# A change to a kernel

A Trainium2 kernel in Tile. Each change is traced through the code before it is run; then its result is given, and at the end why.

## The inputs

From the reference program:

~~~python
kernel_name = 'mk_xattn_ffn_d1_seqx_r2_db2d44'
~~~

The reference program's inputs, by name, type and shape:

~~~text
x: float32 [32, 512, 512]
ctx_1024: float32 [32, 512, 512]
L0_xattn_Wq: float32 [512, 512]
L0_xattn_bq: float32 [512]
L0_xattn_Wk: float32 [512, 512]
L0_xattn_bk: float32 [512]
L0_xattn_Wv: float32 [512, 512]
L0_xattn_bv: float32 [512]
L0_ffn_gate_weight: float32 [8, 512]
L0_ffn_ln_gamma: float32 [512]
L0_ffn_ln_beta: float32 [512]
L0_ffn_wi: float32 [8, 512, 2048]
L0_ffn_wo: float32 [8, 2048, 512]
L0_ffn_conf_w1: float32 [256, 512]
L0_ffn_conf_b1: float32 [256]
L0_ffn_conf_w2: float32 [1, 256]
L0_ffn_conf_b2: float32 [1]
L0_ffn_comp_w: float32 [1, 512]
L0_ffn_comp_b: float32 [1]
~~~

## The kernel

This version passes the check below. Parts that the changes do not touch are left out, as marked.

~~~python
import heapq
from contextlib import ExitStack
import numpy as np
import concourse.bass as bass
import concourse.tile as tile
from concourse import mybir
from concourse._compat import with_exitstack
from concourse.masks import make_identity
F32 = mybir.dt.float32
I32 = mybir.dt.int32
AF = mybir.ActivationFunctionType
ALU = mybir.AluOpType
AX = mybir.AxisListType
P = 128
B, S, D = 32, 512, 512
E, I = 8, 2048
CAP = 1024
TC = S // P
DC = D // P
IC = I // P
EPS = 1e-5
FILTER0 = float(np.exp(4.5j * np.arctan(np.log(1e-10))).real)
UNFILLED = float(1 << 20)
def _constants():
    sig = lambda v: 1.0 / (1.0 + np.exp(-v))
    gain = (
        0.4 * (0.9 * 0.5 + 0.1 * sig(0.7))
        + 0.3 * (0.9 * 0.5 + 0.1 * sig(0.8))
        + 0.3 * (0.9 * 0.5 + 0.1 * sig(0.6))
    )
    h = S // 2
    n = np.arange(h, dtype=np.float64)
# ... lines 33 to 39 stand in the diff
            herm[0] = filt3[0].real
            herm[1:] = filt3[k[1:]] + np.conj(filt3[S - k[1:]])
        else:
            herm[:] = filt3[k] + np.conj(filt3[S - k])
        pack = lambda z: np.concatenate([z.real, z.imag], axis=1)
        f, q, i = pack(e), pack(e * herm), pack(e)
        if c == 0:
            alt = 1.0 - 2.0 * (n % 2)
            f[:, P] = i[:, P] = alt
            q[:, P] = alt * filt3[h].real
# ... lines 50 to 57 stand in the diff
    beta = 2 * 1 + 1 - 2 * 1.5
    wave = 1.0 + 0.1 * np.sin(alpha * lam) * np.cos(-2.0 * lam + beta * lam**2)
    wave = wave.reshape(TC, P).T
    f = lambda a: np.ascontiguousarray(a, dtype=np.float32)
    return {"fwd": f(fwd), "fwdq": f(fwdq), "inv": f(inv), "wave": f(wave)}, float(gain)
def _bc(ap, shape):
    return ap.to_broadcast(shape)
@with_exitstack
def tile_xattn_ffn(ctx: ExitStack, tc: tile.TileContext, a: dict, gain: float):
    nc = tc.nc
    n_tok = B * S
    n_slot = E * CAP
    const = ctx.enter_context(tc.tile_pool(name="const", bufs=1))
    dram = ctx.enter_context(tc.tile_pool(name="dram", bufs=1, space=bass.MemoryType.DRAM))
    tokbuf = dram.tile([n_tok, D], F32, name="tokbuf")
# ... lines 73 to 79 left out
    marks = attention_and_routing(tc, a, gain, ident, gamma, beta, tokbuf, meta)
    experts(tc, a, ident, gamma, beta, tokbuf, meta, marks)
class Timeline:
    def __init__(self):
        self.heap, self.count = [], 0
    def at(self, t, f, *args):
        heapq.heappush(self.heap, (t, self.count, f, args))
        self.count += 1
    def steps(self, t, dt, gen):
        def step():
            for _ in gen:
                yield dt
        self.at(t, step)
    def run(self):
        while self.heap:
            t, _, f, args = heapq.heappop(self.heap)
# ... lines 96 to 100 left out
def in_order(tc, first):
    last = {}
# ... lines 103 to 110 left out
        last[ins.engine] = ins.name
def rsqrt(nc, pool, x, n, name, most, tag):
    y = pool.tile([P, n], F32, tag=f"rs_y{tag}", bufs=1 + (tag == "n"), name=f"rs_{name}", padded_shape=[P, most])
    bits = pool.tile([P, n], I32, tag=f"rs_i{tag}", bufs=1 + (tag == "n"), name=f"rsi_{name}", padded_shape=[P, most])
# ... lines 115 to 118 left out
    t = pool.tile([P, n], F32, tag=f"rs_t{tag}", bufs=1 + (tag == "n"), name=f"rst_{name}", padded_shape=[P, most])
    for _ in range(3):
# ... lines 121 to 126 left out
def exp(nc, pool, x, n, name, most):
    tile1 = lambda tag, dt: pool.tile([P, n], dt, tag=tag, name=f"{tag}_{name}", padded_shape=[P, most], bufs=1)
    ki, k, r, e, two = (
        tile1(t, d) for t, d in (("ex_i", I32), ("ex_k", F32), ("ex_r", F32), ("ex_e", F32), ("ex_2", I32))
    )
    nc.vector.tensor_scalar(ki, x, float(1 / np.log(2)), None, ALU.mult)
# ... lines 133 to 135 left out
    hi = 0.693359375
    nc.vector.scalar_tensor_tensor(r, k, -hi, x, ALU.mult, ALU.add)
    yield e
    nc.vector.scalar_tensor_tensor(r, k, float(hi - np.log(2)), r, ALU.mult, ALU.add)
    yield e
    c = 1 / np.cumprod(np.arange(1.0, 10.0))
# ... lines 142 to 146 left out
    nc.vector.tensor_scalar(two, k, float(1 << 23), float(127 << 23), ALU.mult, ALU.add)
    yield e
    nc.vector.scalar_tensor_tensor(e, e, 1.0, two.bitcast(F32), ALU.add, ALU.mult)
    yield e
def attention_and_routing(tc, a, gain, ident, gamma, beta, tokbuf, meta):
    nc = tc.nc
    x_in, ctx_in = a["x"], a["ctx"]
    H = TC // 2
    HS = S // 2
    L = P + 1
    Q = P // DC
# ... lines 158 to 165 stand in the diff
        pool = lambda name, bufs, **kw: es.enter_context(tc.tile_pool(name=name, bufs=bufs, **kw))
        foldp = pool("foldp", 1)
        inp = pool("inp", 1)
        xsp = pool("xsp", 1)
        fwdp = pool("fwdp", 1)
        fp = pool("fp", 1)
# ... lines 172 to 174 left out
        wp = pool("tables", 1)
        yp = pool("yp", 1)
        resp = pool("resp", 2)
        tokp = pool("tokp", 1)
        xzp = pool("xzp", 2)
        nyp = pool("nyp", 2)
        sm = pool("sm", 2)
        dr = pool("dr", 2, space=bass.MemoryType.DRAM)
        ps_f = pool("ps_f", 2, space=bass.MemoryType.PSUM)
        ps_p = pool("ps_p", 2, space=bass.MemoryType.PSUM)
        ps_t = pool("ps_t", 1, space=bass.MemoryType.PSUM)
        ps_s = pool("ps_s", 1, space=bass.MemoryType.PSUM)
# ... lines 187 to 199 stand in the diff
        gate = wp.tile([P, DC, Q], F32, name="gate")
        four = wp.tile([P, E], F32, name="four")
        ones = wp.tile([P, P], F32, name="ones")
        tri = wp.tile([P, P], F32, name="tri")
        iota8 = wp.tile([P, TC, E], F32, name="iota8")
        iota8m = wp.tile([P, TC, E], F32, name="iota8m")
        itok = wp.tile([P, TC], F32, name="itok")
        empty = wp.tile([P, E * CAP // P, 2], I32, name="empty")
        before = [None] * (B + 1)
        def load_weight(n):
            p, tag = {"k": (resp, "r"), "v": (resp, "r"), "q": (tokp, "tok")}[n]
            plain[n] = p.tile([P, DC, D], F32, tag=tag, name=f"w{n}_plain")
            nc.sync.dma_start(plain[n], rows(a[f"w{n}"]))
        def turn_weight(n, h, copy):
            copy(
                wt[n][:, :, h * HS : (h + 1) * HS].rearrange("p c (f j) -> p c f j", j=2),
                plain[n].rearrange("p c (j h f) -> p c h f j", j=2, h=2)[:, :, h],
            )
        def offsets():
            plain = prodp.tile([1, 3, D], F32, tag="pb", name="bias_plain")
            for i, n in enumerate("qkv"):
                nc.scalar.dma_start(plain[:, i, :], a[f"b{n}"])
            yield 7.5
            t = prodp.tile([1, 3, 4, HS], F32, tag="pa", name="bias_blocks")
            for i, n in enumerate("qkv"):
# ... lines 225 to 234 stand in the diff
            nc.vector.memset(ones, 1.0)
            nc.vector.memset(empty[:, :, 0], int(UNFILLED))
            nc.vector.memset(empty[:, :, 1], 0)
            nc.gpsimd.affine_select(
                tri, ones, pattern=[[1, P]], compare_op=ALU.is_gt, fill=0.0, base=0, channel_multiplier=-1
            )
            for t, pattern, by in ((iota8, [[0, TC], [1, E]], 0), (itok, [[P, TC]], 1)):
                nc.gpsimd.iota(
                    t, pattern=pattern, base=0, channel_multiplier=by, allow_small_or_imprecise_dtypes=True
                )
            tt(four, ident[:, 0:E], ident[:, Q : Q + E], ALU.add)
            for c in range(2, DC):
                tt(four, four, ident[:, c * Q : c * Q + E], ALU.add)
            nc.vector.tensor_scalar(iota8m, iota8, float(-E), None, ALU.add)
            before[0] = sm.tile([P, TC + 1, E], F32, tag="before", name="before_0", bufs=2)
            nc.vector.memset(before[0][:, 0, :], 0.0)
        def load_stats(b):
            w[b]["xs"] = xsp.tile([P, TC, D], F32, tag="xs", name=f"xs_{b}")
            nc.sync.dma_start(w[b]["xs"], tok_rows(x_in[b]))
        def stats(b, t0, t1):
            def sums(t):
                if t == 0:
                    w[b]["total"] = sm.tile([P, TC], F32, tag="total", name=f"total_{b}")
                x = w[b]["xs"][:, t, :]
                nc.scalar.activation(x, x, AF.Identity, accum_out=w[b]["total"][:, t : t + 1])
            def squares(t):
                x = w[b]["xs"][:, t, :]
                nc.scalar.activation(
                    x, x, AF.Square, bias=nmean[:, b, t : t + 1], accum_out=vsum[:, b, t : t + 1]
                )
            for t in range(TC):
                at(t0 + 0.62 * t, sums, t)
                at(t1 + 0.72 * t, squares, t)
            at(t0 + 2.6, lambda: nc.scalar.activation(nmean[:, b, :], w[b]["total"], AF.Copy, scale=-1.0 / D))
        def factors(b0, b1):
            n = (b1 - b0) * TC
            most = 8 * TC
            flat = lambda ap: ap[:, b0:b1, :].rearrange("p b t -> p (b t)")
            tile1 = lambda tag: sm.tile([P, n], F32, tag=tag, name=f"{tag}_{b0}", padded_shape=[P, most], bufs=1)
            v, nm = flat(vsum), flat(nmean)
            arg = sm.tile([P, 2 * n], F32, tag="fa", name=f"fa_{b0}", padded_shape=[P, 2 * most], bufs=1)
            nc.vector.tensor_scalar(arg[:, 0:n], v, 1.0 / D, EPS, ALU.mult, ALU.add)
# ... lines 277 to 279 left out
            for r in rsqrt(nc, sm, arg, 2 * n, f"f{b0}", 2 * most, "f"):
# ... lines 281 to 287 left out
            for s in exp(nc, sm, s0, n, f"{b0}", most):
# ... lines 289 to 294 left out
            for _ in range(10):
# ... lines 296 to 303 left out
            shape = [P, b1 - b0, TC]
            tt(fac[:, b0:b1, :], s.rearrange("p (b t) -> p b t", t=TC), _bc(wave.unsqueeze(1), shape), ALU.mult)
            yield
            tt(flat(off), flat(fac), nm, ALU.mult)
            yield
# ... lines 309 to 319 stand in the diff
                x, x, AF.Identity, bias=off[:, b, t : t + 1], scale=fac[:, b, t : t + 1]
            )
        def forward(b, src, table, tag, t):
            def mm(dc):
# ... lines 324 to 339 stand in the diff
            key = "ps", n, c
            blk = lambda: w[b]["blk", c][:, i]
            def mm(ri):
                if ri == 0:
                    w[b][key] = ps_p.tile([P, 2, D], F32, tag="psp", name=f"pp_{n}_{b}_{c}")
                for dc in range(DC):
                    lo = (c * 2 + ri) * P
                    nc.tensor.matmul(
                        w[b][key][:, ri, :], w[b][f][:, dc, lo : lo + P], wt[n][:, dc, :],
                        start=(dc == 0), stop=(dc == DC - 1),
                    )
            def nyquist():
                if "ny" not in w[b]:
                    w[b]["ny"] = nyp.tile([1, 3, D], F32, tag="ny", name=f"ny_{b}", bufs=1)
                nc.scalar.copy(w[b]["ny"][:, i, :], w[b][key][0:1, 1, :])
            def no_imaginary():
                row = w[b][key][0:1, 1, :]
                nc.scalar.activation(row, row, AF.Copy, scale=0.0)
            def halves():
                w[b]["xz", n, c] = xzp.tile([P, 2, HS], F32, tag="xz", name=f"xz_{n}_{b}_{c}")
                nc.scalar.copy(w[b]["xz", n, c][:, ::-1, :], w[b][key][:, :, HS:])
            def block(part, op):
                if ("blk", c) not in w[b]:
                    w[b]["blk", c] = blkp.tile(
                        [P, 3, 4, 2 * (P if c else L)], F32, tag=f"blk{c}", name=f"blk{c}_{b}"
                    )
                tt(blk()[:, part, 0 : 2 * P], w[b][key][:, :, 0:HS], w[b]["xz", n, c], op)
            at(t0, mm, 0)
            at(t1, mm, 1)
            done = t1 + 3.45
# ... lines 370 to 373 left out
            at(t_blk, block, slice(0, 4, 3), ALU.subtract)
            at(t_blk + 0.6, block, slice(1, 3), ALU.add)
        def nyquist_lanes(b, lo, hi, t, t_blk):
            n = hi - lo
            def out():
                w[b]["nyid", lo] = dr.tile([n, D], F32, tag=f"nyid{n}", name=f"nyid_{b}_{lo}")
                nc.sync.dma_start(
                    w[b]["nyid", lo].rearrange("n d -> (n d)").unsqueeze(0),
                    w[b]["ny"][:, lo:hi, :].rearrange("o n d -> o (n d)"),
                )
            def back():
                w[b]["nyi", lo] = nyp.tile([P, n, 2, 2], F32, tag="nyi", name=f"nyi_{b}_{lo}", padded_shape=[P, 3, 2, 2])
                with nc.allow_non_contiguous_dma(reason="one row"):
                    nc.sync.dma_start(
                        w[b]["nyi", lo], w[b]["nyid", lo].rearrange("n (h f j) -> f n h j", h=2, j=2)
                    )
            def offset():
                nc.gpsimd.dma_start(
                    w[b]["blk", 0][0:1, lo:hi, :, 0 : 2 * P], bias[lo:hi].unsqueeze(0), accum_op=ALU.add
                )
            def spread():
                lane = w[b]["nyi", lo]
                b5 = w[b]["blk", 0][:, lo:hi].rearrange("p n (r q) x -> p n r q x", r=2)[:, :, :, :, 2 * P :]
                nc.gpsimd.tensor_copy(b5[:, :, :, 0, :], lane)
                nc.gpsimd.tensor_copy(b5[:, :, 0, 1, :], lane[:, :, 0, :])
                nc.gpsimd.tensor_scalar(b5[:, :, 1, 1, :], lane[:, :, 1, :], -1.0, None, ALU.mult)
            at(t, out)
            at(t + 2.1, back)
            at(t_blk, offset)
            at(t + 4.6, spread)
        def matrix_product(b, c, second):
# ... lines 405 to 418 left out
            for g in range(2):
                for ri in range(2):
# ... lines 421 to 428 left out
                    else:
                        out = ab[ri][:, g].rearrange("p r (k j) -> p r k j", j=2)
# ... lines 431 to 435 left out
            tt(pa[:, :, 0], pa[:, :, 0], pb[:, :, 1], ALU.subtract)
# ... lines 437 to 439 left out
            o = blkp.tile([P, 8 * L], F32, tag="prod", name=f"o_{name}", bufs=2)
# ... lines 441 to 443 left out
            tt(o4[:, :, :, 0], g4[:, 0, :, :, 0], g4[:, 1, :, :, 1], ALU.subtract)
# ... lines 445 to 447 left out
        def components(b, c):
            if c == 0:
                w[b]["y"] = yp.tile([P, 2, 2, D], F32, tag="y", name=f"y_{b}")
            o5 = w[b]["o", c].rearrange("p (r q) (f j) -> p r q j f", r=2, j=2)
            if c == 0:
                lane = w[b]["nyo"] = nyp.tile([P, 2, 2], F32, tag="nyo", name=f"nyo_{b}")
                tt(lane[:, :, 0], o5[:, 0, 0, :, P], o5[:, 0, 1, :, P], ALU.add)
                tt(lane[:, :, 1], o5[:, 1, 0, :, P], o5[:, 1, 1, :, P], ALU.subtract)
                yield
            y5 = w[b]["y"][:, c].rearrange("p r (j h f) -> p r j h f", j=2, h=2)
            main = slice(0, P)
            tt(y5[:, :, :, 0, :], o5[:, :, 0, :, main], o5[:, :, 1, :, main], ALU.add)
            yield
            tt(y5[:, 0, :, 1, :], o5[:, 1, 0, :, main], o5[:, 1, 1, :, main], ALU.subtract)
            tt(y5[:, 1, :, 1, :], o5[:, 0, 1, :, main], o5[:, 0, 0, :, main], ALU.subtract)
            yield
        def nyquist_row(b, t):
# ... lines 465 to 467 left out
            def back():
                with nc.allow_non_contiguous_dma(reason="one row"):
                    marks["row"] = nc.sync.dma_start(
                        w[b]["y"][0:1, 0, 1, :].rearrange("o (g f) -> o g f", f=P),
                        w[b]["nyod"].rearrange("f (o g) -> o g f", o=1),
# ... lines 473 to 528 stand in the diff
            st = sm.tile([P, 6], F32, tag="bnst", name=f"bn_{b}_{t}")
            nc.vector.bn_stats(st, w[b]["r"][:, t, :])
            nc.vector.bn_aggr(w[b]["mv"][:, t, :], st)
        def norms(b):
            mv = w[b]["mv"]
            arg = sm.tile([P, 2, TC], F32, tag="na", name=f"na_{b}")
            nc.vector.tensor_scalar(arg[:, 0, :], mv[:, :, 1], EPS, None, ALU.add)
            yield
            nc.vector.scalar_tensor_tensor(arg[:, 1, :], arg[:, 0, :], EPS, mv[:, :, 1], ALU.mult, ALU.add)
            yield
            for r in rsqrt(nc, sm, arg.rearrange("p a t -> p (a t)"), 2 * TC, f"n{b}", 2 * TC, "n"):
                yield
            r = r.rearrange("p (a t) -> p a t", a=2)
            w[b]["rs"] = r[:, 1, :]
            w[b]["nm"] = nm = sm.tile([P, 2, TC], F32, tag="nb", name=f"nb_{b}")
            nc.vector.scalar_tensor_tensor(
                nm, r, -1.0, _bc(mv[:, :, 0].unsqueeze(1), [P, 2, TC]), ALU.mult, ALU.mult
            )
            yield
            w[b]["one"] = one = sm.tile([P, TC], F32, tag="n1", name=f"n1_{b}")
            marks["norms"] = nc.vector.tensor_scalar(one, r[:, 0, :], 1.0, None, ALU.add)
            yield
        def token(b, t):
            if t == 0:
                w[b]["tok"] = tokp.tile([P, TC, D], F32, tag="tok", name=f"tok_{b}")
            nc.scalar.activation(
                w[b]["tok"][:, t, :], w[b]["r"][:, t, :], AF.Identity,
                bias=w[b]["nm"][:, 1, t : t + 1], scale=w[b]["rs"][:, t : t + 1],
            )
        def result(b, t):
            r = w[b]["r"][:, t, :]
            nc.scalar.activation(
                r, r, AF.Identity, bias=w[b]["nm"][:, 0, t : t + 1], scale=w[b]["one"][:, t : t + 1]
            )
        def store(b, to, n):
            marks[n, b] = nc.sync.dma_start(tok_rows(to[b * S : (b + 1) * S, :]), w[b][n])
        def transposes(b, dc, ts, psum=None):
            if "tokT" not in w[b]:
                w[b]["tokT"] = tokp.tile([P, DC, S], F32, tag="tokT", name=f"tokT_{b}")
            if ("pt", dc) not in w[b]:
                w[b]["pt", dc] = psum() if psum else ps_t.tile([P, S], F32, tag="pst", name=f"pt_{b}_{dc}")
            for t in ts:
                nc.tensor.transpose(
                    w[b]["pt", dc][:, t * P : (t + 1) * P], w[b]["tok"][:, t, dc * P : (dc + 1) * P], ident
                )
        def turned(b, dc, vector=False):
            to, ps = w[b]["tokT"][:, dc, :], w[b]["pt", dc]
# ... lines 576 to 580 left out
        def logits(b):
# ... lines 582 to 587 left out
        def shares(b):
            w[b]["lps"] = w[b]["tokT"][:, 0, :]
            nc.scalar.copy(w[b]["lps"], w[b]["lp"])
        def add_shares(b):
# ... lines 592 to 596 left out
        def choose(b):
            shape = [P, TC, E]
            tile8 = lambda n: sm.tile(shape, F32, tag=n, name=f"{n}_{b}")
            tile1 = lambda n: sm.tile([P, TC], F32, tag=n, name=f"{n}_{b}")
            bc = lambda ap: _bc(ap.unsqueeze(2), shape)
            lg = w[b]["lg"]
            mx = tile1("mx")
            nc.vector.tensor_reduce(mx, lg, AX.X, ALU.max)
            yield
            d = tile8("d")
            tt(d, lg, bc(mx), ALU.subtract)
            ex = tile8("ex")
            nc.scalar.activation(ex, d, AF.Exp)
            d8 = tile8("d8")
            yield
            nc.vector.tensor_scalar(d8, d, 0.0, float(-E), ALU.is_ge, ALU.mult)
            yield
            tt(d8, d8, iota8, ALU.add)
            yield
            w[b]["top"] = top = tile1("top")
            nc.vector.tensor_reduce(top, d8, AX.X, ALU.min)
            yield
            w[b]["hot"] = hot = tile8("hot")
            tt(hot, iota8m, bc(top), ALU.is_equal)
            yield
            for t in range(TC):
                tt(before[b][:, t + 1, :], before[b][:, t, :], hot[:, t, :], ALU.add)
                yield
            w[b]["row"] = row = sm.tile([P, TC, 2], I32, tag="row", name=f"row_{b}")
            nc.vector.tensor_scalar(row[:, :, 0], itok, float(b * S), None, ALU.add)
            yield
            den = tile1("den")
            nc.vector.tensor_reduce(den, ex, AX.X, ALU.add)
            yield
            nc.vector.reciprocal(row.bitcast(F32)[:, :, 1], den)
            yield
            nc.vector.tensor_scalar(top, top, float(E), float(CAP), ALU.add, ALU.mult)
            yield
        def ranks(b):
            w[b]["rk"] = rk = ps_s.tile([P, TC, E], F32, tag="pss", name=f"rk_{b}")
# ... lines 637 to 639 left out
        def place(b):
            hot, top = w[b]["hot"], w[b]["top"]
            tt(hot, w[b]["rk"], hot, ALU.mult)
            yield
            rank = sm.tile([P, TC], F32, tag="rank", name=f"rank_{b}")
            nc.vector.tensor_reduce(rank, hot, AX.X, ALU.add)
            yield
            tt(top, top, rank, ALU.add)
            yield
            nc.vector.tensor_scalar(rank, rank, float(CAP), UNFILLED, ALU.is_ge, ALU.mult)
            yield
            w[b]["slot"] = slot = sm.tile([P, TC], I32, tag="slot", name=f"slot_{b}")
            marks["slot"] = tt(slot, top, rank, ALU.add)
            yield
        def count(b):
            if b + 1 < B:
                before[b + 1] = sm.tile([P, TC + 1, E], F32, tag="before", name=f"before_{b + 1}", bufs=2)
                nc.vector.tensor_copy(before[b + 1][:, 0, :], before[b][:, TC, :])
        def scatter(b):
            for t in range(TC):
                nc.gpsimd.indirect_dma_start(
                    out=meta[t],
                    out_offset=bass.IndirectOffsetOnAxis(ap=w[b]["slot"][:, t : t + 1], axis=0),
                    in_=w[b]["row"][:, t, :],
                    in_offset=None,
                    bounds_check=E * CAP - 1,
                    oob_is_err=False,
                )
        pair = {}
        def two(dc):
            if dc % 2 == 0:
# ... lines 671 to 756 stand in the diff
            nyquist_row(b, o + pt[2] + 0.7)
            steps(o + pt[3], 1.05, matrix_product(b, 1, False))
            steps(o + pt[4], 1.05, matrix_product(b, 1, True))
# ... lines 760 to 825 stand in the diff
P1, P2, P3, P4, P5, P6, P7 = (0, 0), (1, 2), (6, 3), (3, 6), (4, 4), (5, 5), (2, 1)
def sums_a(nc, s):
    tt = nc.vector.tensor_tensor
    tt(s(4), s(2), s(3), ALU.add)
    tt(s(5), s(4), s(0), ALU.subtract)
    tt(s(6), s(1), s(5), ALU.subtract)
    return tt(s(2), s(0), s(2), ALU.subtract)
def sums_b(nc, s):
    tt = nc.vector.tensor_tensor
    tt(s(4), s(1), s(0), ALU.subtract)
    tt(s(5), s(3), s(4), ALU.subtract)
    tt(s(6), s(2), s(5), ALU.subtract)
    tt(s(1), s(3), s(1), ALU.subtract)
def block_product(nc, psum, temp, name, lhs, rhs, k, out=(None,) * 4, then=(None,) * 4):
    tt = nc.vector.tensor_tensor
    def product(n, which):
        to = psum.tile([P, 2, 256], F32, tag="r", name=f"r{n}_{name}")
        a, b = which
        for m in range(2):
            for i in range(k):
                nc.tensor.matmul(to[:, m, :], lhs(a, m, i), rhs(b, i), start=(i == 0), stop=(i == k - 1))
        return to
    tile = lambda tag, **kw: temp.tile([P, 2, 256], F32, tag=tag, name=f"{tag}_{name}", **kw)
    c = list(out)
    def result(i, place, x, y):
        c[i] = place if c[i] is None else c[i]
# ... lines 852 to 854 left out
    p1, u2, u3 = tile("p1"), tile("u2"), tile("u3", bufs=1)
    nc.scalar.copy(p1, product(1, P1))
    p2 = product(2, P2)
    tt(u2, product(6, P6), p1, ALU.add)
    result(0, p1, p2, p1)
# ... lines 860 to 862 left out
    result(3, tile("u4", bufs=1) if c[3] is None else None, p5, u3)
    result(2, u3, product(4, P4), u3)
    result(1, u2, product(3, P3), u2)
    return c
def experts(tc, a, ident, gamma, beta, tokbuf, meta, marks):
    nc = tc.nc
    after = lambda i: tc.issue_after(getattr(i, "ins", i))
    n_tok = B * S
    SC = CAP // P
    H = min(512, CAP)
# ... lines 873 to 875 left out
    with ExitStack() as es:
# ... lines 877 to 923 left out
        for to, src, mid, op in (
            (tid, ms[:, :, :, 0], both[:, :, :, 0], ALU.min),
            (wgt, ms.bitcast(F32)[:, :, :, 1], both.bitcast(F32)[:, :, :, 1], ALU.max),
        ):
# ... lines 928 to 945 left out
        def turn(e, half, toks):
            t = tp.tile([P, 7, 2, N], F32, tag="xt", name=f"xt_{e}_{half}")
            for dc in range(DC):
                pt = ps_x.tile([P, H], F32, tag="psx", name=f"ept_{e}_{half}_{dc}")
# ... lines 950 to 981 left out
        for e in range(E):
            for half in range(CAP // H):
                last = half == CAP // H - 1
# ... lines 985 to 1012 left out
def _build(inputs):
    import concourse.bacc as bacc
    table, gain = _constants()
# ... lines 1016 to 1038 left out
    args["out"] = nc.dram_tensor("out_0", (B * S, D), F32, kind="ExternalOutput").ap()
# ... lines 1040 to 1047 left out
~~~

## The check

Each version is built for the chip and then run in the instruction-level simulator with its race detector on. The run must end, and the outputs must be finite and agree with the reference within bounds. A version can fail by a data race, a semaphore race, a deadlock, NaN or inf, wrong values, a read of memory that it has not written, or a refusal by the build. The simulator fills memory that was never written with NaN and refuses most reads of bytes that still belong to an earlier tile. Tile gives a tile its slot at its first write; tiles of one tag take their slots in the order in which the code first writes them, while other ready work may be reordered; a deadlock over slots is found when the kernel is built.

## Change 1, to the kernel above

~~~diff
--- before.py
+++ after.py
@@ -33,7 +33,9 @@
     filt3 = np.exp(3j * 1.5 * np.arctan(np.log(np.arange(S, dtype=np.float64) + 1e-10)))
     fwd, fwdq, inv = [], [], []
     for c in range(2):
-        k = 2 * np.arange(P, dtype=np.int64) + c
+        k = 2 * np.arange(P, dtype=np.int64) + 1
+        if c == 0:
+            k = np.concatenate([4 * np.arange(P // 2, dtype=np.int64) + 2 * q for q in range(2)])
         e = np.exp(-2j * np.pi / S * ((np.arange(h)[:, None] * k[None, :]) % S))
         herm = np.zeros(P, np.complex128)
         if c == 0:
@@ -50,8 +52,12 @@
         fwd.append(f)
         fwdq.append(q)
         inv.append(i.T * (0.5 * gain * gain / S))
-    fwd, fwdq = (np.stack(a, axis=1) for a in (fwd, fwdq))
-    inv = np.stack([a.reshape(2, P, h) for a in inv]).transpose(2, 0, 1, 3)
+    def parts(even, odd):
+        even = even[0:P].reshape(P, 2, 2, P // 2).transpose(0, 2, 1, 3).reshape(P, 1, 2 * P)
+        return np.concatenate([even, odd.reshape(2, P, 2 * P).transpose(1, 0, 2)], axis=1)
+    fwd, fwdq = (parts(*a) for a in (fwd, fwdq))
+    inv = [a.reshape(2, P, h).transpose(1, 0, 2) for a in inv]
+    inv = np.concatenate([inv[0][:, :, 0:P], inv[1]], axis=2)
     m = np.arange(S, dtype=np.float64)
     lam = m / S
     alpha = float(np.clip(1.0 * (1.0 + 0.5 * (1.5 - 2.0) / 2.0), 0.1, 3.0))
@@ -158,8 +164,8 @@
     first = len(nc.cur_bb.bb.instructions)
     plan = Timeline()
     at, steps = plan.at, plan.steps
-    ROW = 66.1
-    base = [0.0] + [58.2 + ROW * b for b in range(B + 2)]
+    ROW = 61.0
+    base = [0.0] + [53.2 + ROW * b for b in range(B + 2)]
     end = base[B]
     marks = {}
     with ExitStack() as es:
@@ -187,13 +193,12 @@
         tt = nc.vector.tensor_tensor
         tok_rows = lambda ap: ap.rearrange("(t p) d -> p t d", p=P)
         rows = lambda ap: ap.rearrange("(c p) n -> p c n", p=P)
-        places = lambda ap: ap.rearrange("(t p) c f -> p c t f", p=P)
         w = [{} for _ in range(B)]
         nmean, vsum, fac, off = (wp.tile([P, B, TC], F32, name=n) for n in ("nmean", "vsum", "fac", "off"))
         wave = wp.tile([P, TC], F32, name="wave")
-        fwd = fwdp.tile([P, 2, H, 2 * P], F32, name="fwd")
-        fwdq = fwdp.tile([P, 2, H, 2 * P], F32, name="fwdq")
-        inv = wp.tile([P, 2, 2, HS], F32, name="inv")
+        fwd = fwdp.tile([P, 1 + H, 2 * P], F32, name="fwd")
+        fwdq = fwdp.tile([P, 1 + H, 2 * P], F32, name="fwdq")
+        inv = wp.tile([P, 2, P + HS], F32, name="inv")
         wt = {n: wtp.tile([P, DC, D], F32, name=f"w{n}") for n in "kvq"}
         bias = dr.tile([3, 4, HS], F32, name="bias", bufs=1)
         plain = {}
@@ -225,10 +230,10 @@
                 by = S * FILTER0 if n == "q" else S / gain
                 src = plain[:, i, :].rearrange("o (j h f) -> o h f j", h=2, j=2)
                 for k, (h, sign) in enumerate(((0, 1), (0, 1), (1, 1), (1, -1))):
-                    nc.vector.tensor_scalar(
+                    nc.gpsimd.tensor_scalar(
                         t[:, i, k, :].rearrange("o (f j) -> o f j", j=2), src[:, h], sign * by, None, ALU.mult
                     )
-                    yield 0.31
+                    yield 0.5
             nc.sync.dma_start(bias.rearrange("n k x -> (n k x)").unsqueeze(0), t.rearrange("o n k x -> o (n k x)"))
         def small_tables():
             nc.vector.memset(gate, 0.0)
@@ -309,11 +314,17 @@
         def load(b, n, src):
             w[b][n] = inp.tile([P, TC, D], F32, tag=n, name=f"{n}_{b}")
             nc.sync.dma_start(w[b][n], tok_rows(src[b]))
-        def fold(b, n, tag, c):
-            if c == 0:
+        def fold(b, n, tag, i, eng=nc.gpsimd):
+            if i == 0:
                 w[b][tag] = foldp.tile([P, 2, H, D], F32, tag=tag, name=f"{tag}_{b}")
-            src = w[b][n]
-            tt(w[b][tag][:, c], src[:, 0:H, :], src[:, H:TC, :], (ALU.add, ALU.subtract)[c])
+            src, to = w[b][n], w[b][tag]
+            out, l, r, op = (
+                (to[:, 1], src[:, 0:H, :], src[:, H:TC, :], ALU.subtract),
+                (src[:, 0:H, :], src[:, 0:H, :], src[:, H:TC, :], ALU.add),
+                (to[:, 0, 0, :], src[:, 0, :], src[:, 1, :], ALU.add),
+                (to[:, 0, 1, :], src[:, 0, :], src[:, 1, :], ALU.subtract),
+            )[i]
+            eng.tensor_tensor(out, l, r, op)
         def scale(b, t):
             x = w[b]["x"][:, t, :]
             nc.scalar.activation(
@@ -324,16 +335,21 @@
                 if dc == 0:
                     w[b][tag] = fp.tile([P, DC, S], F32, tag=tag, name=f"{tag}_{b}")
                 w[b]["ps", tag, dc] = ps = ps_f.tile([P, S], F32, tag="psf", name=f"ps_{tag}_{b}_{dc}")
-                for c in range(2):
-                    for i in range(H):
-                        nc.tensor.matmul(
-                            ps[:, c * HS : (c + 1) * HS],
-                            w[b][src][:, c, i, dc * P : (dc + 1) * P], table[:, c, i, :],
-                            start=(i == 0), stop=(i == H - 1),
-                        )
+                even = ps[:, 0:HS].rearrange("p (r q f) -> p q r f", r=2, q=2)
+                for i in range(H):
+                    nc.tensor.matmul(
+                        ps[:, HS:], w[b][src][:, 1, i, dc * P : (dc + 1) * P], table[:, 1 + i, :],
+                        start=(i == 0), stop=(i == H - 1),
+                    )
+                for q in range(2):
+                    nc.tensor.matmul(
+                        even[:, q], w[b][src][:, 0, q, dc * P : (dc + 1) * P],
+                        table[:, 0, q * P : (q + 1) * P].rearrange("p (r f) -> p r f", r=2),
+                        start=True, stop=True,
+                    )
             for dc in range(DC):
-                at(t + 1.75 * dc, mm, dc)
-                at(t + 1.75 * (dc + 1) + 0.05, lambda dc=dc: nc.scalar.copy(w[b][tag][:, dc, :], w[b]["ps", tag, dc]))
+                at(t + 1.31 * dc, mm, dc)
+                at(t + 1.31 * (dc + 1) + 0.05, lambda dc=dc: nc.scalar.copy(w[b][tag][:, dc, :], w[b]["ps", tag, dc]))
         def project(b, n, c, t0, t1, t_blk):
             i = "qkv".index(n)
             f = "qf" if n == "q" else "cf"
@@ -473,56 +489,59 @@
                     )
             at(t, out)
             at(t + 2.1, back)
-        def inverse(b, t, c, ps):
+        def inverse_even(b):
+            for q in range(2):
+                w[b]["ps", q] = ps_f.tile([P, D], F32, tag="psf", name=f"even_{b}_{q}")
+            for ri in range(2):
+                for q in range(2):
+                    k = slice(q * P // 2, (q + 1) * P // 2)
+                    nc.tensor.matmul(
+                        w[b]["ps", q], inv[k, ri, 0:P], w[b]["y"][k, 0, ri, :], start=(ri == 0), stop=(ri == 1)
+                    )
+        def second(b):
+            w[b]["r"] = resp.tile([P, TC, D], F32, tag="r", name=f"r_{b}")
+            nc.scalar.copy(w[b]["r"][:, 1, :], w[b]["ps", 1])
+        def even(b, t):
+            r = w[b]["r"]
+            tt(r[:, t, :], w[b]["ps", 0], r[:, 1, :], (ALU.add, ALU.subtract)[t])
+        def inverse_odd(b, t):
+            w[b]["ps", t] = ps = ps_f.tile([P, D], F32, tag="psf", name=f"odd_{b}_{t}")
             for ri in range(2):
                 nc.tensor.matmul(
-                    ps, inv[:, c, ri, t * P : (t + 1) * P], w[b]["y"][:, c, ri, :], start=(ri == 0), stop=(ri == 1)
-                )
-        def residual(b, t0):
-            def mm(t, c):
-                w[b]["ps", t, c] = ps = ps_f.tile([P, D], F32, tag="psf", name=f"att_{b}_{t}_{c}")
-                inverse(b, t, c, ps)
-            def odd(t):
-                w[b]["odd", t] = xzp.tile([P, D], F32, tag="odd", name=f"odd_{b}_{t}", bufs=1)
-                nc.scalar.copy(w[b]["odd", t], w[b]["ps", t, 1])
-            def half(t, h, op):
-                if t == 0 and h == 0:
-                    w[b]["r"] = resp.tile([P, TC, D], F32, tag="r", name=f"r_{b}")
-                tt(w[b]["r"][:, h * H + t, :], w[b]["ps", t, 0], w[b]["odd", t], op)
+                    ps, inv[:, ri, (1 + t) * P : (2 + t) * P], w[b]["y"][:, 1, ri, :], start=(ri == 0), stop=(ri == 1)
+                )
+        def odd(b, t, h, last=False):
+            r = w[b]["r"]
+            part = r[:, (h if last else 0) * H + t, :]
+            tt(r[:, h * H + t, :], part, w[b]["ps", t], (ALU.add, ALU.subtract)[h])
+        def add_input(b):
+            nc.gpsimd.dma_start(w[b]["r"], tok_rows(x_in[b]), accum_op=ALU.add)
+        def residual(b, t_even, t_odd, t_input):
+            at(t_even, inverse_even, b)
+            at(t_even + 1.85, second, b)
+            at(t_even + 2.55, even, b, 0)
+            at(t_even + 3.15, even, b, 1)
             for t in range(H):
-                s = t0 + 3.45 * t
-                at(s, mm, t, 1)
-                at(s + 1.75, mm, t, 0)
-                at(s + 1.8, odd, t)
-                at(s + 3.5, half, t, 0, ALU.add)
-                at(s + 4.1, half, t, 1, ALU.subtract)
-            at(t0 + 8.4, lambda: nc.gpsimd.dma_start(w[b]["r"], tok_rows(x_in[b]), accum_op=ALU.add))
-        def residual_last(b, t_even, t_odd, dt):
-            def even(t):
-                if t == 0:
-                    w[b]["even"] = ps_p.tile([P, 2, D], F32, tag="psp", name=f"even_{b}")
-                inverse(b, t, 0, w[b]["even"][:, t, :])
-            def copy(t, h):
-                if t == 0 and h == 0:
-                    w[b]["r"] = resp.tile([P, TC, D], F32, tag="r", name=f"r_{b}")
-                nc.scalar.copy(w[b]["r"][:, h * H + t, :], w[b]["even"][:, t, :])
-            def odd(t):
-                w[b]["ps", t, 1] = ps = ps_f.tile([P, D], F32, tag="psf", name=f"att_{b}_{t}")
-                inverse(b, t, 1, ps)
-            def add(t, h, op):
-                r = w[b]["r"][:, h * H + t, :]
-                tt(r, r, w[b]["ps", t, 1], op)
+                at(t_odd + 1.75 * t, inverse_odd, b, t)
+                at(t_odd + 1.75 * (t + 1) + 0.1, odd, b, t, 1)
+                at(t_odd + 1.75 * (t + 1) + 0.7, odd, b, t, 0)
+            at(t_input, add_input, b)
+        def residual_last(b, t_even, t_odd):
+            def copy(t):
+                r = w[b]["r"]
+                nc.scalar.copy(r[:, H + t, :], r[:, t, :])
+            at(t_even, inverse_even, b)
+            at(t_even + 1.85, second, b)
             for t in range(H):
-                at(t_even + 1.75 * t, even, t)
-                at(t_even + 1.75 * (t + 1) + 0.1, copy, t, 0)
-                at(t_even + 1.75 * (t + 1) + 0.7, copy, t, 1)
-                at(t_odd + dt * t, odd, t)
-                s = t_odd + dt * (t + 1) + 0.1
-                at(s, add, t, 0, ALU.add)
-                at(s + 0.6, add, t, 1, ALU.subtract)
+                at(t_even + 2.55 + 0.6 * t, even, b, t)
+                at(t_even + 3.2 + 0.7 * t, copy, t)
+                at(t_odd + 1.75 * t, inverse_odd, b, t)
+                s = t_odd + 1.75 * (t + 1) + 0.1
+                at(s, odd, b, t, 0, True)
+                at(s + 0.6, odd, b, t, 1, True)
                 at(s + 1.2, bn, b, t)
                 at(s + 1.9, bn, b, H + t)
-            at(t_even + 4.6, lambda: nc.gpsimd.dma_start(w[b]["r"], tok_rows(x_in[b]), accum_op=ALU.add))
+            at(t_even + 4.7, add_input, b)
         def bn(b, t):
             if "mv" not in w[b]:
                 w[b]["mv"] = sm.tile([P, TC, 2], F32, tag="mv", name=f"mv_{b}")
@@ -671,86 +690,84 @@
                 pair[dc // 2] = ps_p.tile([P, 2, S], F32, tag="psp", name=f"pt_pair_{dc // 2}")
             return pair[dc // 2][:, dc % 2, :]
         at(-8.0, load, 0, "ctx", ctx_in)
-        for c in range(2):
-            at(-7.9 + 0.1 * c, lambda c=c: nc.scalar.dma_start(fwd[:, c], places(a["fwd"])[:, c]))
-        at(-7.7, load_stats, 0)
-        at(-7.6, load_weight, "k")
-        at(-7.5, load, 0, "x", x_in)
-        at(-7.4, load_weight, "v")
+        for lo, hi in ((1, 1 + H), (0, 1)):
+            at(-7.9, lambda lo=lo, hi=hi: nc.scalar.dma_start(fwd[:, lo:hi], a["fwd"][:, lo:hi]))
+        at(-7.7, load_weight, "k")
+        at(-7.6, load_weight, "v")
+        at(-7.5, load_stats, 0)
+        at(-7.4, load, 0, "x", x_in)
         at(-7.3, offsets)
         at(-7.1, lambda: nc.sync.dma_start(wave, a["wave"]))
-        for c in range(2):
-            at(-7.0 + 0.1 * c, lambda c=c: nc.sync.dma_start(fwdq[:, c], places(a["fwdq"])[:, c]))
+        at(-7.0, lambda: nc.sync.dma_start(fwdq, a["fwdq"]))
         at(-6.8, load_weight, "q")
         at(-6.6, small_tables)
-        at(9.8, load_stats, 1)
-        at(9.9, load, 1, "ctx", ctx_in)
-        at(27.8, load, 1, "x", x_in)
-        at(27.9, lambda: nc.sync.dma_start(inv, a["inv"]))
-        at(28.0, lambda: nc.sync.dma_start(gate[:, :, 0:E], rows(a["gate"])))
+        at(14.4, load, 1, "ctx", ctx_in)
+        at(14.6, load_stats, 1)
+        at(24.0, lambda: nc.sync.dma_start(inv, a["inv"]))
+        at(24.1, lambda: nc.sync.dma_start(gate[:, :, 0:E], rows(a["gate"])))
+        at(33.1, load, 1, "x", x_in)
         for t in range(TC):
             at(40.0 + 0.1 * t, lambda t=t: nc.sync.dma_start(meta[t].rearrange("(p c) w -> p c w", p=P), empty))
         for h in range(2):
-            at(4.6 + 1.2 * h, turn_weight, "k", h, nc.vector.tensor_copy)
-            at(11.0 + 1.3 * h, turn_weight, "v", h, nc.scalar.copy)
-            at(18.2 + 1.3 * h, turn_weight, "q", h, nc.scalar.copy)
-        stats(0, 2.1, 4.8)
-        ahead = [(0, 22.0, 25.2), (0, 44.2, 47.0), (0, 57.5, 60.5)]
-        ahead += [(1, 11.0, 14.0), (1, 22.5, 25.4), (1, 47.0, 49.9), (1, 56.0, 60.2)]
+            at(0.6 + 1.3 * h, turn_weight, "k", h, nc.vector.tensor_copy)
+            at(6.0 + 1.3 * h, turn_weight, "v", h, nc.scalar.copy)
+            at(22.0 + 1.3 * h, turn_weight, "q", h, nc.scalar.copy)
+        stats(0, 8.8, 11.6)
+        ahead = [(0, 24.6, 28.0), (0, 40.0, 43.5)]
+        ahead += [(1, 2.0, 5.0), (1, 17.6, 20.6), (1, 28.5, 37.0), (1, 47.0, 55.0)]
         for b in range(2, B):
-            ahead += [(b, 25.6, 43.5)] + [(b, 53.5, 60.2)] * (b < 6)
+            ahead += [(b, 22.7, 36.0)] + [(b, 47.0, 55.0)] * (b < 6)
         for b, (row, t0, t1) in zip(range(1, B), ahead):
             stats(b, base[row] + t0, base[row] + t1)
             if b + 1 < B:
                 at(base[row] + t1 + 3.0, load_stats, b + 1)
-        steps(9.9, 0.21, factors(0, 1))
-        steps(28.3, 0.21, factors(1, 2))
-        steps(base[1] + 6.0, 0.3, factors(2, 4))
-        for b in (4, 8, 16, 24):
-            steps(base[b - 2] + 3.0, 1.15, factors(b, 2 * b if b < 16 else b + 8))
+        steps(15.0, 0.21, factors(0, 1))
+        steps(35.2, 0.19, factors(1, 2))
+        steps(base[1] + 9.4, 0.38, factors(2, 4))
+        for b0, b1 in ((4, 7), (7, 13), (13, 20), (20, 27), (27, B)):
+            steps(base[b0 - 2] + 36.0, 0.6, factors(b0, b1))
         for b in range(B):
             o = base[b]
             last = b == B - 1
             if b == 0:
-                for c in range(2):
-                    at(-2.4 + 1.2 * c, fold, 0, "ctx", "cs", c)
-                    at(25.2 + 1.2 * c, fold, 0, "x", "qs", c)
+                for i in range(4):
+                    at((-2.4, -1.3, -0.2, 0.4)[i], fold, 0, "ctx", "cs", i, nc.vector)
+                    at((29.6, 30.7, 31.8, 32.4)[i], fold, 0, "x", "qs", i, nc.vector)
                 for t in range(TC):
-                    at(21.7 + 0.7 * t, scale, 0, t)
+                    at(26.7 + 0.7 * t, scale, 0, t)
             if b + 1 < B:
-                tx, tc_, tq = {0: (54.6, 33.0, 60.2), 1: (33.0, 39.0, 41.5)}.get(b, (17.8, 24.6, 27.0))
+                tx, tc_, tq, tq2 = {0: (46.0, 26.7, 49.0, 54.6), 1: (36.0, 30.5, 39.2, 44.8)}.get(
+                    b, (10.7, 10.0, 18.5, 31.0)
+                )
                 for t in range(TC):
-                    at(o + tx + 0.73 * t, scale, b + 1, t)
-                for c in range(2):
-                    at(o + tc_ + 1.2 * c, fold, b + 1, "ctx", "cs", c)
-                    at(o + tq + 1.2 * c, fold, b + 1, "x", "qs", c)
+                    at(o + tx + 0.74 * t, scale, b + 1, t)
+                for i in range(4):
+                    at(o + tc_ + (0.0, 2.8, 5.6, 7.0)[i], fold, b + 1, "ctx", "cs", i)
+                    at(o + (tq, tq + 2.8, tq2, tq2 + 1.4)[i], fold, b + 1, "x", "qs", i)
                 if b + 2 < B:
-                    at(o + tc_ + 2.7, load, b + 2, "ctx", ctx_in)
-                    at(o + tq + 2.7, load, b + 2, "x", x_in)
+                    at(o + tc_ + 8.5, load, b + 2, "ctx", ctx_in)
+                    at(o + tq2 + 2.9, load, b + 2, "x", x_in)
             forward(b, "cs", fwd, "cf", o)
             if b == 0:
-                times = {"k0": (9.6, 13.05, 18.2), "v0": (16.5, 20.0, 25.1), "k1": (23.4, 26.9, 31.6)}
-                times |= {"v1": (30.3, 33.8, 38.5), "q0": (44.4, 47.85, 53.0), "q1": (51.3, 54.8, 59.5)}
-                forward(0, "qs", fwdq, "qf", 37.3)
+                times = {"k0": (5.9, 9.35, 14.6), "v0": (12.8, 16.25, 21.5), "k1": (19.7, 23.15, 27.4)}
+                times |= {"v1": (26.6, 30.05, 34.3), "q0": (39.4, 42.85, 48.1), "q1": (46.3, 49.75, 54.0)}
+                forward(0, "qs", fwdq, "qf", 33.6)
             else:
-                times = {"k0": (14.0, 17.45, 22.6), "q0": (21.35, 25.25, 30.4), "v0": (29.1, 33.0, 38.2)}
-                times |= {"k1": (45.2, 48.65, 53.2), "q1": (52.4, 55.85, 67.1), "v1": (59.3, 62.7, 77.3)}
+                times = {"k0": (10.5, 13.95, 19.2), "q0": (17.85, 21.8, 27.0), "v0": (25.65, 29.55, 34.8)}
+                times |= {"k1": (36.6, 43.5, 47.6), "q1": (47.2, 50.65, 54.8), "v1": (54.15, 57.6, 68.2)}
                 if last:
-                    times |= {"v0": (29.1, 33.0, 44.6), "q1": (52.4, 55.85, 60.1), "v1": (59.3, 62.7, 69.9)}
-                forward(b, "qs", fwdq, "qf", o + 7.0)
+                    times |= {"v1": (54.15, 59.4, 64.4)}
+                forward(b, "qs", fwdq, "qf", o + 5.25)
             for n, (t0, t1, tb) in times.items():
                 project(b, n[0], int(n[1]), o + t0, o + t1, o + tb)
-            if last:
-                nyquist_lanes(b, 0, 2, o + 29.4, o + 31.8)
-                nyquist_lanes(b, 2, 3, o + 37.2, o + 46.0)
-                pt = 36.0, 46.5, 55.2, 61.3, 71.2, 79.8
-            elif b == 0:
-                nyquist_lanes(b, 1, 3, o + 24.6, o + 26.6)
-                nyquist_lanes(b, 0, 1, o + 51.9, o + 54.4)
-                pt = 32.9, 58.2, 66.8, 42.0, 68.6, 77.2
+            if b == 0:
+                nyquist_lanes(b, 1, 3, o + 20.9, o + 23.0)
+                nyquist_lanes(b, 0, 1, o + 46.9, o + 49.5)
+                pt = 27.0, 55.5, 64.1, 40.5, 66.0, 74.5
             else:
-                nyquist_lanes(b, 0, 3, o + 37.2, o + 39.6)
-                pt = 46.0, 55.9, 64.2, 68.3, 78.6, 87.0
+                nyquist_lanes(b, 0, 2, o + 26.0, o + 28.4)
+                nyquist_lanes(b, 2, 3, o + 33.6, o + 36.1)
+                pt = (30.7, 41.0, 49.6, 55.9, 65.8, 74.2) if last else (30.7, 46.6, 56.0, 59.5, 69.5, 80.5)
             steps(o + pt[0], 1.05, matrix_product(b, 0, False))
             steps(o + pt[1], 1.05, matrix_product(b, 0, True))
             steps(o + pt[2], 0.6, components(b, 0))
@@ -760,66 +777,66 @@
             steps(o + pt[5], 0.6, components(b, 1))
             o1, o2 = base[b + 1], base[b + 2]
             if not last:
-                residual(b, o1 + 37.5)
+                residual(b, o1 + 34.0, o1 + 40.0, o1 + 46.0)
             if b < B - 2:
                 for t in range(TC):
-                    at(o1 + 65.9 + 0.7 * t, bn, b, t)
-                    at(o2 + (11.1, 12.9, 14.6, 15.3)[t], token, b, t)
-                    at(o2 + 55.5 + 0.72 * t, result, b, t)
-                steps(o1 + 68.8, 0.45, norms(b))
-                at(o2 + 16.3, store, b, tokbuf, "tok")
-                at(o2 + 58.6, store, b, a["out"], "r")
-                for dc, (t0, t1) in enumerate(((20.95, 22.5), (24.85, 25.4), (28.7, 30.4), (32.6, 33.2))):
+                    at(o2 + 1.5 + 0.7 * t, bn, b, t)
+                    at(o2 + 13.7 + 0.74 * t, token, b, t)
+                    at(o2 + 50.4 + 0.74 * t, result, b, t)
+                steps(o2 + 4.4, 0.5, norms(b))
+                at(o2 + 16.8, store, b, tokbuf, "tok")
+                at(o2 + 53.5, store, b, a["out"], "r")
+                for dc, (t0, t1) in enumerate(((17.42, 19.2), (21.35, 22.0), (25.2, 26.8), (29.1, 29.8))):
                     at(o2 + t0, transposes, b, dc, range(TC))
                     at(o2 + t1, turned, b, dc)
-                at(o2 + 36.47, logits, b)
-                at(o2 + 38.0, shares, b)
-                at(o2 + 44.45, add_shares, b)
-                steps(o2 + 45.3, 0.3, choose(b))
-                at(o2 + 50.2, count, b)
+                at(o2 + 32.97, logits, b)
+                at(o2 + 34.1, shares, b)
+                at(o2 + 35.75, add_shares, b)
+                steps(o2 + 36.8, 0.45, choose(b))
+                at(o2 + 44.6, count, b)
                 late = 7.2 * (b == B - 3)
-                at(o2 + 52.1 + late, ranks, b)
-                steps(o2 + 53.3 + late, 0.35, place(b))
-                at(o2 + 55.6 + late, scatter, b)
+                at(o2 + 46.95 + late, ranks, b)
+                steps(o2 + 48.0 + late, 0.35, place(b))
+                at(o2 + 50.0 + late, scatter, b)
             elif b == B - 2:
                 for t in range(TC):
-                    at(end - 8.8 + 0.7 * t, bn, b, t)
-                    at(end + 4.6 + 0.72 * t, token, b, t)
-                    at(end + 17.0 + 0.72 * t, result, b, t)
-                steps(end - 4.6, 0.6, norms(b))
-                at(end + 7.4, store, b, tokbuf, "tok")
-                at(end + 20.0, store, b, a["out"], "r")
+                    at(end + 14.9 + 0.7 * t, bn, b, t)
+                    at(end + 20.8 + 0.72 * t, token, b, t)
+                    at(end + 35.0 + 0.72 * t, result, b, t)
+                steps(end + 17.7, 0.18, norms(b))
+                at(end + 23.7, store, b, tokbuf, "tok")
+                at(end + 38.0, store, b, a["out"], "r")
                 for dc in range(DC):
-                    other = lambda dc=dc: ps_f.tile([P, S], F32, tag="psf", name=f"pt_{B - 2}_{dc}")
-                    at(end + 7.5 + 0.9 * dc, transposes, b, dc, range(TC), other if dc % 2 else None)
-                    at(end + 8.1 + 0.9 * dc, turned, b, dc)
-                at(end + 11.8, logits, b)
-                at(end + 12.5, shares, b)
-                at(end + 13.3, add_shares, b)
-                steps(end + 13.6, 0.45, choose(b))
-                at(end + 18.65, ranks, b)
-                at(end + 20.4, count, b)
-                steps(end + 20.6, 0.35, place(b))
-                at(end + 22.5, scatter, b)
+                    other = lambda dc=dc: ps_p.tile([P, 2, S], F32, tag="psp", name=f"pt_{B - 2}_{dc}")[:, 0, :]
+                    at(end + 23.7 + 0.9 * dc, transposes, b, dc, range(TC), other if dc % 2 else None)
+                    at(end + 24.3 + 0.9 * dc, turned, b, dc)
+                at(end + 27.6, logits, b)
+                at(end + 28.0, shares, b)
+                at(end + 28.6, add_shares, b)
+                steps(end + 29.2, 0.17, choose(b))
+                at(end + 31.2, ranks, b)
+                at(end + 32.2, count, b)
+                steps(end + 32.3, 0.2, place(b))
+                at(end + 33.4, scatter, b)
             else:
-                residual_last(b, end + 0.1, end + 15.1, 1.75)
-                steps(end + 21.7, 0.25, norms(b))
+                residual_last(b, o + 57.6, end + 15.0)
+                steps(end + 21.6, 0.25, norms(b))
                 for t in range(TC):
-                    at(end + 25.6 + 0.72 * t, token, b, t)
-                    at(end + 34.2 + 0.72 * t, result, b, t)
+                    at(end + 25.5 + 0.72 * t, token, b, t)
+                    at(end + 38.5 + 0.72 * t, result, b, t)
                     for dc in range(DC):
-                        at(end + 26.3 + 0.72 * t, transposes, b, dc, (t,), lambda dc=dc: two(dc))
-                at(end + 28.5, store, b, tokbuf, "tok")
-                at(end + 37.1, store, b, a["out"], "r")
+                        at(end + 28.8 + 0.72 * t, transposes, b, dc, (t,), lambda dc=dc: two(dc))
+                at(end + 28.4, store, b, tokbuf, "tok")
+                at(end + 41.4, store, b, a["out"], "r")
                 for dc in range(DC):
-                    at(end + 29.3 + 0.7 * (dc // 2), turned, b, dc, dc % 2 == 1)
-                at(end + 30.8, logits, b)
-                at(end + 31.9, shares, b)
-                at(end + 32.6, add_shares, b)
-                steps(end + 33.0, 0.22, choose(b))
-                at(end + 35.4, ranks, b)
-                steps(end + 36.4, 0.22, place(b))
-                at(end + 37.6, scatter, b)
+                    at(end + 31.8 + 0.7 * (dc // 2), turned, b, dc, dc % 2 == 1)
+                at(end + 33.3, logits, b)
+                at(end + 34.4, shares, b)
+                at(end + 35.1, add_shares, b)
+                steps(end + 35.5, 0.22, choose(b))
+                at(end + 37.9, ranks, b)
+                steps(end + 38.9, 0.22, place(b))
+                at(end + 40.1, scatter, b)
         plan.run()
         in_order(tc, first)
         return marks
~~~

### Trace

1. The hunks, in the diff's order.
 - `_constants`: the even frequencies are reordered to 4f, then 4f+2; `fwd`/`fwdq` become [128, 3, 256] and `inv` [128, 2, 384].
 - `ROW` 66.1→61.0, and `base[1]` 58.2→53.2.
 - Tiles `fwd`, `fwdq` and `inv` take the new shapes; `places` goes.
 - `offsets` moves its multiplies to gpsimd.
 - `fold` becomes four pieces, with an in-place add in the input tile, on gpsimd by default.
 - `forward`: the even half is split by q, and the `psf` output is strided.
 - The inverse becomes `inverse_even`/`second`/`even`/`inverse_odd`/`odd`, in tags `psf` and `r`; the `odd` tile of `xzp` goes.
 - The plan has new times for loads, stats, factors, folds, projections and tails.

2. Tables. For c=0, k = [0,4,..,252, 2,6,..,254]. `k[0]` is still 0, so `herm[0]`, column P (Nyquist, `alt`) and the row at partition 0 keep their places. `even[0:P].reshape(P,2,2,64).transpose(0,2,1,3)` gives rows of (q, r, f). For 4f+2 the factor at n+128 is −1, which fits `src0 - src1`; for 4f and for Nyquist it is +1, which fits the sum. `parts` yields 1+2 blocks of 256 and `inv` has 128+256 columns. Both match the tiles.

3. `offsets` on gpsimd: operands `t` and `src` come from `prodp`, an SBUF pool by its use as a DMA target. GpSimd may not touch PSUM, and nothing here does.

4. `forward`, PSUM. `ps` is [128, 512] F32, one 2 KiB bank. The odd group has start at i=0 and stop at i=1, and it completes before the even matmuls issue. Each even matmul is a single one with start=True. Does a later start spoil the odd columns? As the Trainium skill's PSUM page puts it, a starting matmul clears written bits over the bank but not data, and no group is left open. The data stands. The layout (r q f) puts re at 0:128 and im at 128:256, as `lo = (c * 2 + ri) * P` expects.

5. `inverse_even`. Rows 0:64 and 64:128 are two row tiles, and the two groups are interleaved over ri. Do they share a bank? `w[b]["ps", q] = ps_f.tile([P, D], ...)` makes one tile per q, so each row tile has its own bank. The operands agree: `inv[k, ri, 0:P]` is [64,128] and y is [64,512], on the same partitions.

6. Recombination. r1=B; r0=A+B; r1=A−B. Then `odd` with h=1 writes r[2+t]=r[t]−O before h=0 writes r[t]+O, so the source is still intact. Each `tt` has one PSUM input. In the last row, `copy` at 3.2 and 3.9 precedes `add_input` at 4.7. The key ("ps", t) is overwritten at t_odd=40.0, after `even` at 37.15.

7. Slots, middle row, times relative to the row.
 - `psf` (two bufs): cf reads at 1.36..5.29, qf writes 5.25..9.18, even at 34.0 with reads to 37.15, odd at 40.0 and 41.75. Each write follows the reads of the tile two back.
 - `psp`: k0 10.5–19.8, q0 17.85–27.6, v0 25.65–35.4, k1 36.6–48.2, q1 47.2–55.4, v1 54.15–68.8. The next row's q0 at 78.85 follows v1. Fits.
 - `y` (one buf): written at 56.6, and the previous one is last read at 41.75.
 - `r` (two bufs): r_b at base[b+1]+35.85, while r_{b-2} is stored at base[b]+53.5.

8. Folds, middle row. ctx at 10.0, 12.8, 15.6, 17.0, with its reload at 18.5. x is scaled by 12.92, folded at 18.5, 21.3, 31.0, 32.4 and reloaded at 33.9. Consumption is in the next row, from 61.0 on. Row 0 preparing batch 1: qs_1 pieces at 49.0, 51.8, 54.6, 56.0, and `forward(1, "qs")` at 58.45. All four are issued first.

9. Folds, first trip (b=0). The times are `(-2.4, -1.3, -0.2, 0.4)[i]` for "cs". Piece i=3 writes `to[:, 0, 1, :]` and is issued at 0.4. `forward(b, "cs", fwd, "cf", o)` runs with o = `base[0]` = 0.0, and `at(t + 1.31 * dc, mm, dc)` puts mm(0) at 0.0. Is the piece written before that matmul is traced? `Timeline` pops by t from a heap, so the order is -2.4, -1.3, -0.2, 0.0 (mm 0), 0.4 (piece 3), 1.31 (mm 1). mm(0) runs `for q in range(2)`, and at q=1 takes `w[b][src][:, 0, q, ...]`, which is cs[:, 0, 1, 0:128].

10. Could something else fill those bytes first? cs_0 is the first tile of tag `cs` in `foldp`. Piece 0 writes `to[:, 1]`, piece 1 writes the input tile, and piece 2 writes `to[:, 0, 0, :]`. None covers [0,1]. Could Tile move the write ahead? The matmul is traced as an earlier reader and the subtraction as a later writer, so the dependency is write-after-read and holds the write back. The old code folded all of `cs` before its forward and had no such gap. mm(1) to mm(3) come after 0.4 and are sound.

11. For comparison, the qs pieces of b=0 are at 29.6, 30.7, 31.8, 32.4 against `forward` at 33.6: sound. Only the ctx fold of batch 0 is late.

12. Factors. `factors(0, 1)` runs from 15.0 in steps of 0.21, against `scale` at 26.7, so 55 steps fit. The yields stand in left-out lines, so their count stays open. Stats inputs precede each call: batch 3's squares end at base[1]+7.16, before 9.4.

13. Weighing. The certain fault is step 9: on every schedule the q=1 matmul for dc=0 of batch 0 reads 128 columns of cs_0 that nothing has written. The simulator holds NaN there, so NaN would follow into cf and the outputs, but the read of unwritten memory is met first. The forecast is a failure by that read.

Verdict before the run: it reads memory that it has not written, or goes out of bounds (chance of passing: 5 in 100).

### Result

The version read memory that it had not written, or went out of bounds.

~~~text
RuntimeError: Attempt to read data for sbuf tensor cs_0_186 (id: 36) accessed memory that's uninitialized
~~~

## Trying a fix

Step 9 found this fault. The message's tensor cs_0_186 is its cs_0: piece 3, at 0.4, is traced after the matmul of dc=0, at 0.0. The last number of `(-2.4, -1.3, -0.2, 0.4)` must fall below 0.0 and stay behind piece 1, whose sum it reads.

~~~diff
--- before.py
+++ after.py
@@ -732,5 +732,5 @@
             if b == 0:
                 for i in range(4):
-                    at((-2.4, -1.3, -0.2, 0.4)[i], fold, 0, "ctx", "cs", i, nc.vector)
+                    at((-2.4, -1.3, -0.2, -0.1)[i], fold, 0, "ctx", "cs", i, nc.vector)
                     at((29.6, 30.7, 31.8, 32.4)[i], fold, 0, "x", "qs", i, nc.vector)
                 for t in range(TC):
~~~

At -0.1 the last piece is traced after pieces 0 to 2 and before the matmul at 0.0, so every column of cs_0 has a writer first. No tile is added, and the next vector work, the turn of the k weight at 0.6, keeps its place. The other printed folds precede their forwards. What remains is a hidden second fault: the yield counts of `factors` and `norms`, and the operand order in `matrix_product`, rest on left-out lines. Chance of passing: 80 in 100.

The patched version passed the check.

The pass confirms the order and clears the listed risks for the simulator; the patched version was not run on a chip. The patch cures the fault and gives up no part of the change. The cause's "must fall below 0.0" is too strict: at 0.0 the fold, pushed before `forward`, has the lower `self.count` and pops first. Starting batch 0's `forward` after 0.4 would be another place. The doubt over `factors`, `norms` and `matrix_product` rested on left-out lines.

## Why change 1 failed

The deciding rule comes from the code: `Timeline` fixes the program order by time, then by `self.count`, and a producer popped after its reader does not feed it. Before the change, the two ctx folds of batch 0, at -2.4 and -1.2, both preceded 0.0.

A chip would be harmed too (not run): by the code order the matmul takes whatever the SBUF bytes held, so cf_0 is wrong.

The trace in hindsight. The forecast before the first run was right. Step 9 decided it, and step 10 closed the ways out: no other piece writes those bytes, and the dependency runs from reader to writer. The pass of the patched version, which differs only in the time of the last ctx piece, settles, for the simulator, the reordered tables, the strided `psf` output and the two row tiles in separate tiles. It also settles the yields of `factors`, which step 12 left open over left-out lines. None of this settles the chip. The trace named no second fault.

To carry over. When work is split into more pieces inside a schedule that is popped by time, check for every batch, and above all for one whose times are written out as literals, that each piece pops before the first reader of the bytes it writes. At equal times the one pushed first pops first.
